# First version of a fused graph-aggregation and nibble-MLP kernel in direct Bass: on-chip counting sort of edges by source tile, row gather, one-hot matmul aggregation, then the layer-normed MLP

A Trainium2 kernel in raw Bass, reviewed for correctness before it was run.

## The reference

~~~python
import numpy as np
import jax
import jax.numpy as jnp
def _softmax(x, axis=-1):
    return jax.nn.softmax(x, axis=axis)
def _gelu(x):
    return jax.nn.gelu(x, approximate=True)
def _silu(x):
    return jax.nn.silu(x)
def _sigmoid(x):
    return jax.nn.sigmoid(x)
def _layernorm(x, axis=-1, eps=1e-05):
    m = jnp.mean(x, axis=axis, keepdims=True)
    v = jnp.var(x, axis=axis, keepdims=True)
    return (x - m) / jnp.sqrt(v + eps)
def _scatter_add(tgt, idx, src, axis=0):
    return tgt.at[idx].add(src)
def _segment_sum(src, seg, n):
    return jax.ops.segment_sum(src, seg, n)
kernel_name = 'mk_gnn_ffn_d1_gnn_r8_0d09bc'
def setup_inputs(seed: int=0):
    np.random.seed(seed)
    _w = jnp.asarray
    def _rec_inputs():
        import jax
        import jax.numpy as jnp
        _gk = jax.random.key(seed)
        x = -0.000125 + 0.9999 * jax.random.normal(jax.random.fold_in(_gk, 1), (8192, 512), jnp.float32)
        src = jax.random.randint(jax.random.fold_in(_gk, 2), (131072,), 0, 8192, jnp.int32)
        dst = jax.random.randint(jax.random.fold_in(_gk, 3), (131072,), 0, 8192, jnp.int32)
        _o = jnp.argsort(dst, stable=True)
        src = src[_o]
        dst = dst[_o]
        edge_weight = jax.random.uniform(jax.random.fold_in(_gk, 12), (131072,), jnp.float32, 0.0, 0.999998)
        return (x, src, dst, edge_weight)
    x, src, dst, edge_weight = _rec_inputs()
    def _L0_gnn_setup():
        import jax, jax.numpy as jnp
        import numpy as np
        N_NODES = 8192
        N_EDGES = 65536
        FEAT_DIM = 512
        EMBED_DIM = 512
        key = jax.random.key(seed)
        k1, k2, k3, k4, k5 = jax.random.split(key, 5)
        x = jax.random.normal(k1, (N_NODES, FEAT_DIM), dtype=jnp.float32)
        limit = float(np.sqrt(6.0 / (EMBED_DIM + FEAT_DIM)))
        weight = jax.random.uniform(k2, (EMBED_DIM, FEAT_DIM), dtype=jnp.float32, minval=-limit, maxval=limit)
        row = jax.random.randint(k3, (N_EDGES,), 0, N_NODES, dtype=jnp.int64)
        col = jax.random.randint(k4, (N_EDGES,), 0, N_NODES, dtype=jnp.int64)
        vals = jax.random.uniform(k5, (N_EDGES,), dtype=jnp.float32)
        return {'x': x, 'weight': weight, 'row': row, 'col': col, 'vals': vals}
    _L0_gnn_all = _L0_gnn_setup()
    _L0_gnn_in = {k: v for k, v in _L0_gnn_all.items() if k in ('weight',)}
    del _L0_gnn_all
    def _L0_ffn_setup():
        import jax, jax.numpy as jnp
        import numpy as np
        MARK_AX = 0
        OP_MUL = 1
        OPCODE_BASE = 2
        ALU_LO, ALU_HI = (64, 80)
        AX_CARRY_LO, AX_CARRY_HI = (96, 112)
        OUTPUT_LO, OUTPUT_HI = (128, 144)
        NIB_A, NIB_B, RESULT, OP_START = (0, 1, 2, 3)
        GE_DIM = 160
        N_POS = 8
        N_LAYERS = 7
        OPCODE = 27
        def _decode_nibble(x16):
            return jnp.argmax(x16 > 0.5, axis=-1).astype(x16.dtype)
        key = jax.random.key(seed)
        k1, k2, k3 = jax.random.split(key, 3)
        x_bd = jax.random.uniform(k1, (4, 1024, 512), dtype=jnp.float32)
        W = jax.random.normal(k2, (N_LAYERS, GE_DIM, GE_DIM), dtype=jnp.float32) * 0.05
        b = jax.random.normal(k3, (N_LAYERS, GE_DIM), dtype=jnp.float32) * 0.01
        return {'x_bd': x_bd, 'W': W, 'b': b}
    _L0_ffn_all = _L0_ffn_setup()
    _L0_ffn_in = {k: v for k, v in _L0_ffn_all.items() if k in ('W', 'b')}
    del _L0_ffn_all
    return {'x': x, 'src': src, 'dst': dst, 'edge_weight': edge_weight, 'L0_gnn_weight': _L0_gnn_in['weight'], 'L0_ffn_W': _L0_ffn_in['W'], 'L0_ffn_b': _L0_ffn_in['b']}
def reference(x, src, dst, edge_weight, L0_gnn_weight, L0_ffn_W, L0_ffn_b):
    import jax
    import jax.numpy as jnp
    def _L0_gnn_ref(x, weight, row, col, vals):
        import jax, jax.numpy as jnp
        import numpy as np
        N_NODES = 8192
        N_EDGES = 65536
        FEAT_DIM = 512
        EMBED_DIM = 512
        h = jnp.einsum('nf,ef->ne', x, weight)
        msgs = vals[:, None] * h[col]
        out = jax.ops.segment_sum(msgs, row, num_segments=N_NODES)
        return out
    def _L0_ffn_ref(x_bd, W, b):
        import jax, jax.numpy as jnp
        import numpy as np
        MARK_AX = 0
        OP_MUL = 1
        OPCODE_BASE = 2
        ALU_LO, ALU_HI = (64, 80)
        AX_CARRY_LO, AX_CARRY_HI = (96, 112)
        OUTPUT_LO, OUTPUT_HI = (128, 144)
        NIB_A, NIB_B, RESULT, OP_START = (0, 1, 2, 3)
        GE_DIM = 160
        N_POS = 8
        N_LAYERS = 7
        OPCODE = 27
        def _decode_nibble(x16):
            return jnp.argmax(x16 > 0.5, axis=-1).astype(x16.dtype)
        B, S, D = x_bd.shape
        mask = (x_bd[..., MARK_AX] >= 0.5) & (x_bd[..., OP_MUL] >= 0.5)
        a_lo = _decode_nibble(x_bd[..., ALU_LO:ALU_LO + 16])
        a_hi = _decode_nibble(x_bd[..., ALU_HI:ALU_HI + 16])
        b_lo = _decode_nibble(x_bd[..., AX_CARRY_LO:AX_CARRY_LO + 16])
        b_hi = _decode_nibble(x_bd[..., AX_CARRY_HI:AX_CARRY_HI + 16])
        op_val = x_bd[..., OPCODE_BASE + OPCODE]
        x_ge = jnp.zeros((B, S, N_POS, GE_DIM), dtype=x_bd.dtype)
        x_ge = x_ge.at[..., 0, NIB_A].set(a_lo)
        x_ge = x_ge.at[..., 1, NIB_A].set(a_hi)
        x_ge = x_ge.at[..., 0, NIB_B].set(b_lo)
        x_ge = x_ge.at[..., 1, NIB_B].set(b_hi)
        x_ge = x_ge.at[..., :, OP_START + OPCODE].set(op_val[..., None])
        h = x_ge
        for i in range(N_LAYERS):
            h = jnp.einsum('bspd,ed->bspe', h, W[i]) + b[i]
            if i < N_LAYERS - 1:
                h = jax.nn.relu(h)
        res_lo = jnp.clip(jnp.round(h[..., 0, RESULT]), 0, 15).astype(jnp.int32)
        res_hi = jnp.clip(jnp.round(h[..., 1, RESULT]), 0, 15).astype(jnp.int32)
        m = mask[..., None].astype(x_bd.dtype)
        add_lo = 2.0 * jax.nn.one_hot(res_lo, 16, dtype=x_bd.dtype) * m
        add_hi = 2.0 * jax.nn.one_hot(res_hi, 16, dtype=x_bd.dtype) * m
        out = x_bd.at[..., OUTPUT_LO:OUTPUT_LO + 16].add(add_lo)
        out = out.at[..., OUTPUT_HI:OUTPUT_HI + 16].add(add_hi)
        return out
    x = x + _L0_gnn_ref(_layernorm(x, axis=-1), L0_gnn_weight, src, dst, edge_weight)
    x = x + _L0_ffn_ref(_layernorm(x, axis=-1)[None], L0_ffn_W, L0_ffn_b)[0]
    return x
_drawn_inputs = setup_inputs
def setup_inputs(seed=0):
    import zlib
    import numpy as np
    out = dict(_drawn_inputs(seed))
    spreads = {}
    factors = {}
    for name, (base, spread) in spreads.items():
        noise = np.random.default_rng([zlib.crc32(name.encode()), seed]).standard_normal(out[name].shape)
        drawn = base * np.exp(spread * noise) if base else spread * noise
        out[name] = jnp.asarray(drawn.astype(out[name].dtype))
    for name, factor in factors.items():
        out[name] = (out[name] * factor).astype(out[name].dtype)
    return out
~~~

## The kernel

A first version; none has passed the check yet.

The kernel sorts the edges on chip by 128-node source tile. It counts them, assigns every edge a rank, and scatters (dst, local row, weight) records into a padded DRAM table, while the layer norm and the h = LN(x)·Wᵀ rows are computed alongside. It then walks 1088 chunks of 128 edges, gathers rows of h, splits weight·row into two float32r parts, and sums them per node tile in four rotating PSUM banks with one-hot matmuls, adding each finished tile into the resident x. A last phase layer-norms x again, decodes the nibbles into five features, runs the seven-layer MLP for both positions, adds the masked one-hots and stores the result. Ordering is by hand-written semaphores with static or loop-derived thresholds, except that PE's wait on `s_aggfree` takes its threshold from a tile counter kept in a register.

~~~python
from contextlib import ExitStack
import concourse.bass as bass
from concourse import mybir
F32 = mybir.dt.float32
F32R = mybir.dt.float32r
I32 = mybir.dt.int32
BF16 = mybir.dt.bfloat16
ALU = mybir.AluOpType
ACT = mybir.ActivationFunctionType
AX_X = mybir.AxisListType.X
def gnn_ffn(nc, x, src, dst, edge_weight, gnn_w, ffn_w, ffn_b, out):
    P = 128
    N, D = x.shape
    E = src.shape[0]
    T = N // P
    COLS = E // P
    CHUNKS = COLS + T
    BLK = 16
    ROWS = CHUNKS * P
    KD = D // P
    REC = 3
    Q = 8
    S_ITERS = COLS // (4 * Q)
    RING = 8
    PART = 4
    AGG = 4
    LOADS = 8
    L, G = ffn_w.shape[0], ffn_w.shape[1]
    REM = G - P
    NT = 4
    GRP = T // NT
    MARK_AX, OP_MUL, OPVAL = 0, 1, 2 + 27
    IN_A, IN_B, IN_OP, RESULT = 0, 1, 3 + 27, 2
    NIB0, OUT0 = 64, 128
    EPS = 1e-5
    MAGIC = float(3 << 22)
    ZW = 272
    assert CHUNKS % (2 * BLK) == 0 and S_ITERS * 2 == T and REM == 32
    ctx = ExitStack()
    with ctx:
        def sb(name, shape, dt=F32):
            return ctx.enter_context(nc.sbuf_tensor(name, shape, dt))
        def sem(name):
            return ctx.enter_context(nc.semaphore(name))
        h_dram = nc.dram_tensor("h_rows", [N, D], F32, kind="Internal").ap()
        rec_dram = nc.dram_tensor("edge_records", [ROWS, REC], F32, kind="Internal").ap()
        x1 = sb("x1", [P, T, D])
        REGION = 12544
        region = sb("region", [P, REGION])
        at = [0]
        def carve(n, dt=F32):
            at[0] += n
            assert at[0] <= REGION, at[0]
            v = region[:, at[0] - n:at[0]]
            return v if dt == F32 else v.bitcast(dt)
        src_i = carve(COLS, I32)
        dst_i = carve(COLS, I32)
        weight = carve(COLS)
        tile_f = carve(COLS)
        local_i = carve(COLS, I32)
        w_load = carve(KD * D).rearrange("p (k f) -> p k f", k=KD)
        wT = carve(KD * D).rearrange("p (k f) -> p k f", k=KD)
        tail = carve(4 * D)
        xn = tail[:, 0:D]
        xnT = tail[:, D:2 * D].rearrange("p (k n) -> p k n", k=KD)
        h_out = tail[:, 2 * D:4 * D].rearrange("p (s f) -> p s f", s=2)
        junk = tail[:, 0:COLS].bitcast(BF16).rearrange("p (s t) -> p s t", s=2)
        is_first = tail[0:T, 0:CHUNKS]
        iota_c = carve(CHUNKS)[0:T, :]
        src_f = h_out.rearrange("p s f -> p (s f)")
        tile_i = w_load.rearrange("p k f -> p (k f)")[:, 0:COLS].bitcast(I32)
        gathered = region[:, 0:RING * D].rearrange("p (s f) -> p s f", s=RING)
        hi = sb("hi", [P, PART, D], F32R)
        lo = sb("lo", [P, PART, D], F32R)
        onehot = sb("onehot", [P, PART, P], F32R)
        at[0] = RING * D
        LH = L - 2
        fw_load = carve(LH * G).rearrange("p (l d) -> p l d", l=LH)
        fw_load_r = carve(LH * G)[0:REM, :].rearrange("p (l d) -> p l d", l=LH)
        fwT = carve(LH * G).rearrange("p (l e) -> p l e", l=LH)
        fwT_r = carve(LH * G)[0:2 * REM, :].rearrange("p (l e) -> p l e", l=LH)
        fw_in = carve(2 * G)[0:5, :].rearrange("p (s e) -> p s e", s=2)
        act_m = carve(4 * NT * P).rearrange("p (b s n) -> p b s n", b=2, s=2)
        act_r = carve(2 * NT * P)[0:2 * REM, :].rearrange("p (b n) -> p b n", b=2)
        feat = carve(NT * P)[0:5, :]
        nib = carve(NT * 4 * 16).rearrange("p (t g j) -> p t g j", t=NT, g=4)
        rev16 = carve(NT * 4 * 16).rearrange("p (t g j) -> p t g j", t=NT, g=4)
        hot = carve(NT * 2 * 16).rearrange("p (t s j) -> p t s j", t=NT, s=2)
        xn_f = region[:, 0:2 * NT * D].rearrange("p (b t f) -> p b t f", b=2, t=NT)
        iota_t = sb("iota_t", [P, T])
        iota_p = sb("iota_p", [P, P])
        ident = sb("ident", [P, P])
        before = sb("before", [P, P])
        ones = sb("ones", [P, P])
        zeros = sb("zeros", [P, ZW])
        below = sb("below", [P, T + 1])
        count = sb("count", [P, T])
        counter = sb("counter", [P, 2, T])
        hit = sb("hit", [P, 2, T])
        tot_i = sb("tot_i", [T, 2], I32)
        n_chunks = sb("n_chunks", [T, 2])
        first = sb("first", [T, 1])
        first_diag = sb("first_diag", [T, T])
        flags = sb("flags", [1, CHUNKS + 8], I32)
        rank_f = sb("rank_f", [P, 4 * Q])
        rank_i = sb("rank_i", [P, 4 * Q], I32)
        row_a = sb("row_a", [P, 4 * Q], I32)
        row_b = sb("row_b", [P, 4 * Q], I32)
        row_c = sb("row_c", [P, 4 * Q], I32)
        row = sb("row", [P, 4 * Q], I32)
        rec = sb("rec", [P, 4 * Q, REC])
        stats = sb("stats", [P, 6])
        mv = sb("mv", [P, 2])
        sd = sb("sd", [P, 1])
        rstd = sb("rstd", [P, 1])
        eps = sb("eps", [P, 1])
        meta = sb("meta", [P, 2, BLK, REC])
        f_stats = sb("f_stats", [P, NT, 6])
        f_mv = sb("f_mv", [P, NT, 2])
        f_sd = sb("f_sd", [P, NT])
        f_rstd = sb("f_rstd", [P, NT])
        f_mask = sb("f_mask", [P, 2, NT])
        f_top = sb("f_top", [P, NT, 4])
        f_val = sb("f_val", [P, NT, 4])
        f_in = sb("f_in", [P, NT, 5])
        f_res = sb("f_res", [P, 2, NT * 2])
        bias = sb("bias", [P, L - 1])
        bias_r = sb("bias_r", [2 * REM, L - 1])
        fw_out = sb("fw_out", [P, 1])
        fw_out_r = sb("fw_out_r", [2 * REM, 1])
        b_out = sb("b_out", [P, 1])
        psum = ctx.enter_context(nc.psum_tensor("psum", [P, 8 * D], F32))
        def bank(i, n=1):
            return psum[:, i * D:(i + n) * D]
        s_src, s_dst, s_wt, s_w = sem("src_loaded"), sem("dst_loaded"), sem("weight_loaded"), sem("w_loaded")
        s_x = [sem(f"x_loaded{i}") for i in range(LOADS)]
        s_fill = sem("records_cleared")
        s_const = sem("constants")
        s_v = sem("vector_steps")
        s_cnt = sem("counted")
        s_tot = sem("totals")
        s_nch = sem("chunks_per_tile")
        s_first = sem("first_chunks")
        s_diag = sem("first_diag_ready")
        s_base = sem("group_bases")
        s_isf = sem("is_first_ready")
        s_flagm = sem("flags_summed")
        s_flags = sem("flags_ready")
        s_wtr, s_wev = sem("w_transposed"), sem("w_evacuated")
        s_split = sem("edges_split")
        s_rank = sem("rank_steps")
        s_row = sem("rows_ready")
        s_rec = sem("records_ready")
        s_scat = [sem(f"scattered{q}") for q in range(4)]
        s_var, s_sd, s_xn = sem("variance"), sem("deviation"), sem("normalised")
        s_tr, s_tev, s_mm, s_hev = sem("transposed"), sem("xnT_ready"), sem("multiplied"), sem("h_evacuated")
        s_hst = [sem(f"h_stored{u}") for u in range(2)]
        s_meta = [sem(f"meta_loaded{u}") for u in range(2)]
        s_gat = [sem(f"rows_gathered{k}") for k in range(RING)]
        s_hi = sem("hi_ready")
        s_op = sem("operands_ready")
        s_done = sem("chunks_summed")
        s_aggfree = sem("agg_banks_free")
        s_x1 = sem("x1_ready")
        s_st = sem("ln_steps")
        s_conv = sem("row_steps")
        s_fw, s_fin, s_fb = sem("ffn_w_loaded"), sem("ffn_in_loaded"), sem("ffn_b_loaded")
        s_fz = sem("ffn_in_cleared")
        s_fwt, s_fwe = sem("ffn_w_transposed"), sem("ffn_w_evacuated")
        s_rev = sem("rev16_ready")
        s_ln = sem("ffn_ln_steps")
        s_fvar, s_fsd = sem("ffn_variance"), sem("ffn_deviation")
        s_feat, s_ftr, s_fte = sem("features_ready"), sem("features_transposed"), sem("features_evacuated")
        s_pr, s_p0, s_p1 = sem("rem_summed"), sem("main0_summed"), sem("main1_summed")
        s_ar, s_a0, s_a1 = sem("rem_ready"), sem("main0_ready"), sem("main1_ready")
        s_res, s_hot, s_y = sem("results_summed"), sem("one_hots_added"), sem("outputs_ready")
        s_out = [sem(f"stored{b}") for b in range(2)]
        block = ctx.enter_context(nc.Block())
        def plain(eng):
            eng.wait_ge(s_const, 7)
        @block.sync
        def _(sp):
            sp.dma_start(src_i, src.rearrange("(p t) -> p t", p=P)).then_inc(s_src, 16)
            sp.dma_start(dst_i, dst.rearrange("(p t) -> p t", p=P)).then_inc(s_dst, 16)
            sp.dma_start(weight, edge_weight.rearrange("(p t) -> p t", p=P)).then_inc(s_wt, 16)
            for i in range(LOADS):
                n = T // LOADS
                sp.dma_start(x1[:, i * n:(i + 1) * n, :],
                             x[i * n * P:(i + 1) * n * P, :].rearrange("(t p) f -> p t f", p=P)).then_inc(s_x[i], 16)
            sp.wait_ge(s_const, 7)
            for i in range(ROWS * REC // P // ZW):
                sp.dma_start(rec_dram.rearrange("(p r) c -> p (r c)", p=P)[:, i * ZW:(i + 1) * ZW],
                             zeros[:, :]).then_inc(s_fill, 16)
            sp.wait_ge(s_split, 4)
            sp.dma_start(w_load, gnn_w.rearrange("(k p) f -> p k f", p=P)).then_inc(s_w, 16)
            with sp.Fori(0, S_ITERS) as it:
                for u in range(2):
                    sp.wait_ge(s_hev, it * 2 + (u + 1))
                    sp.dma_start(h_dram[bass.ds((it * 2 + u) * P, P), :], h_out[:, u, :]).then_inc(s_hst[u], 16)
            for q in range(4):
                sp.wait_ge(s_scat[q], 16 * Q * S_ITERS)
            rec_v = rec_dram.rearrange("(b p k) c -> p b (k c)", p=P, k=BLK)
            for u in range(2):
                sp.dma_start(meta[:, u, :, :].rearrange("p k c -> p (k c)"), rec_v[:, u, :]).then_inc(s_meta[u], 16)
            sp.wait_ge(s_fz, 1)
            sp.dma_start(fw_load, ffn_w[1:L - 1, 0:P, :].rearrange("l e d -> e l d")).then_inc(s_fw, 16)
            sp.dma_start(fw_load_r, ffn_w[1:L - 1, P:G, :].rearrange("l e d -> e l d")).then_inc(s_fw, 16)
            with nc.allow_non_contiguous_dma(reason="columns of the first layer, and the biases: a few hundred words"):
                for r, s, c in ((0, 0, IN_A), (2, 0, IN_B), (4, 0, IN_OP), (1, 1, IN_A), (3, 1, IN_B), (4, 1, IN_OP)):
                    sp.dma_start(fw_in[r:r + 1, s, :], ffn_w[0:1, :, c]).then_inc(s_fin, 16)
                sp.dma_start(bias[:, :], ffn_b[0:L - 1, 0:P].rearrange("l e -> e l")).then_inc(s_fb, 16)
                for s in range(2):
                    sp.dma_start(bias_r[s * REM:(s + 1) * REM, :],
                                 ffn_b[0:L - 1, P:G].rearrange("l e -> e l")).then_inc(s_fb, 16)
                    sp.dma_start(fw_out_r[s * REM:(s + 1) * REM, :],
                                 ffn_w[L - 1, RESULT:RESULT + 1, P:G].rearrange("a e -> e a")).then_inc(s_fb, 16)
                sp.dma_start(fw_out[:, :], ffn_w[L - 1, RESULT:RESULT + 1, 0:P].rearrange("a e -> e a")).then_inc(s_fb, 16)
                sp.dma_start(b_out[:, :], ffn_b[L - 1:L, RESULT:RESULT + 1].to_broadcast([P, 1])).then_inc(s_fb, 16)
            with sp.Fori(1, CHUNKS // (2 * BLK)) as it:
                for u in range(2):
                    sp.wait_ge(s_op, it * (2 * BLK) + (RING + (u - 1) * BLK))
                    sp.dma_start(meta[:, u, :, :].rearrange("p k c -> p (k c)"),
                                 rec_v[:, bass.ds(it * 2 + u, 1), :]).then_inc(s_meta[u], 16)
            with sp.Fori(0, GRP // 2) as it:
                for b in range(2):
                    sp.wait_ge(s_y, it * 2 + (b + 1))
                    sp.dma_start(out[bass.ds((it * 2 + b) * NT * P, NT * P), :].rearrange("(t p) f -> p t f", p=P),
                                 xn_f[:, b, :, :]).then_inc(s_out[b], 16)
            for b in range(2):
                sp.wait_ge(s_out[b], 16 * (GRP // 2))
        @block.gpsimd
        def _(pool):
            pool.memset(zeros[:, :], 0.0).then_inc(s_const, 1)
            pool.iota(iota_t[:, :], [[1, T]], base=0, channel_multiplier=0,
                      allow_small_or_imprecise_dtypes=True).then_inc(s_const, 1)
            pool.iota(iota_p[:, :], [[1, P]], base=0, channel_multiplier=0,
                      allow_small_or_imprecise_dtypes=True).then_inc(s_const, 1)
            pool.iota(iota_c, [[1, CHUNKS]], base=0, channel_multiplier=0,
                      allow_small_or_imprecise_dtypes=True).then_inc(s_const, 1)
            pool.memset(ones[:, :], 1.0).then_inc(s_const, 1)
            pool.wait_ge(s_const, 5)
            pool.affine_select(out=before[:, :], in_=ones[:, :], compare_op=ALU.is_gt, fill=0.0, base=0,
                               pattern=[[1, P]], channel_multiplier=-1).then_inc(s_const, 1)
            pool.affine_select(out=ident[:, :], in_=ones[:, :], compare_op=ALU.is_equal, fill=0.0, base=0,
                               pattern=[[1, P]], channel_multiplier=-1).then_inc(s_const, 1)
            pool.wait_ge(s_fill, 16 * (ROWS * REC // P // ZW))
            with pool.Fori(0, S_ITERS) as it:
                for q in range(4):
                    plain(pool)
                    pool.wait_ge(s_row, it * 4 + (q + 1))
                    pool.wait_ge(s_rec, it * 4 + (q + 1))
                    for j in range(q * Q, q * Q + Q):
                        pool.indirect_dma_start(rec_dram, bass.IndirectOffsetOnAxis(ap=row[:, j:j + 1], axis=0),
                                                rec[:, j, :], None).then_inc(s_scat[q], 16)
            for u in range(2):
                pool.wait_ge(s_hst[u], 16 * S_ITERS)
            with pool.Fori(0, CHUNKS // (2 * BLK)) as it:
                for u in range(2):
                    for j in range(BLK):
                        plain(pool)
                        if j == 0:
                            pool.wait_ge(s_meta[u], it * 16 + 16)
                        pool.wait_ge(s_op, it * (2 * BLK) + (u * BLK + j + 1))
                        pool.indirect_dma_start(
                            gathered[:, j % RING, :], None, h_dram,
                            bass.IndirectOffsetOnAxis(ap=meta[:, u, j, 0:1].bitcast(I32), axis=0),
                        ).then_inc(s_gat[j % RING], 16)
            pool.wait_ge(s_fwe, 1)
            pool.iota(rev16.rearrange("p t g j -> p (t g) j"), [[0, NT * 4], [-1, 16]], base=16, channel_multiplier=0,
                      allow_small_or_imprecise_dtypes=True).then_inc(s_rev, 1)
            with pool.Fori(0, GRP // 2) as it:
                for b in range(2):
                    pool.wait_ge(s_hot, it * 2 + (b + 1))
                    pool.tensor_tensor(xn_f[:, b, :, :], xn_f[:, b, :, :], x1[:, bass.ds((it * 2 + b) * NT, NT), :],
                                       ALU.add).then_inc(s_y, 1)
        @block.scalar
        def _(act):
            act.preload_act_table(ACT.Sqrt)
            for k in range(KD):
                act.wait_ge(s_wtr, k + 1)
                act.activation(wT[:, k, :], bank(k), ACT.Copy).then_inc(s_wev, 1)
            act.wait_ge(s_split, 4)
            act.wait_ge(s_dst, 16)
            act.wait_ge(s_wt, 16)
            with act.Fori(0, S_ITERS) as it:
                for u in range(2):
                    for q in (2 * u, 2 * u + 1):
                        act.wait_ge(s_scat[q], it * (16 * Q))
                        c = bass.ds((it * 4 + q) * Q, Q)
                        r = rec[:, q * Q:(q + 1) * Q, :]
                        act.activation(r[:, :, 0].bitcast(I32), dst_i[:, c], ACT.Copy)
                        act.activation(r[:, :, 1], local_i[:, c], ACT.Copy)
                        act.activation(r[:, :, 2], weight[:, c], ACT.Copy).then_inc(s_rec, 1)
                    n = it * 2 + (u + 1)
                    act.wait_ge(s_var, n)
                    act.activation(sd[:, :], mv[:, 1:2], ACT.Sqrt, bias=eps[:, 0:1]).then_inc(s_sd, 1)
                    act.wait_ge(s_tr, n)
                    act.activation(xnT.rearrange("p k n -> p (k n)"), bank(4), ACT.Copy).then_inc(s_tev, 1)
                    act.wait_ge(s_mm, n)
                    act.wait_ge(s_hst[u], it * 16)
                    act.activation(h_out[:, u, :], bank(5), ACT.Copy).then_inc(s_hev, 1)
            act.wait_ge(s_fwt, 1)
            for l in range(LH):
                act.activation(fwT[:, l, :], psum[:, l * 512:l * 512 + G], ACT.Copy)
                act.activation(fwT_r[0:REM, l, :], psum[0:REM, l * 512 + 256:l * 512 + 256 + G], ACT.Copy)
                last = act.activation(fwT_r[REM:2 * REM, l, :], psum[0:REM, l * 512 + 256:l * 512 + 256 + G], ACT.Copy)
            last.then_inc(s_fwe, 1)
            with act.Fori(0, CHUNKS // RING) as it:
                for k in range(RING):
                    b = (it // 2) % 2
                    w = meta[:, bass.ds(b, 1), bass.ds((it % 2) * RING + k, 1), 2]
                    act.wait_ge(s_gat[k], it * 16 + 16)
                    act.wait_ge(s_done, it * RING + (k + 1))
                    act.activation(hi[:, k % PART, :], gathered[:, k, :], ACT.Copy,
                                   scale=w.rearrange("p a b -> p (a b)")).then_inc(s_hi, 1)
            act.wait_ge(s_fb, 16 * 7)
            with act.Fori(0, GRP // 2) as it:
                for b in range(2):
                    g = it * 2 + b
                    act.wait_ge(s_fvar, g + 1)
                    act.activation(f_sd[:, :], f_mv[:, :, 1], ACT.Sqrt, bias=eps[:, 0:1]).then_inc(s_fsd, 1)
                    act.wait_ge(s_ftr, g + 1)
                    act.activation(feat, bank(6)[0:5, :], ACT.Copy).then_inc(s_fte, 1)
                    for l in range(L - 1):
                        act.wait_ge(s_pr, g * (L - 1) + (l + 1))
                        act.activation(act_r[:, l % 2, :], bank(3 * (l % 2) + 2)[0:2 * REM, :], ACT.Relu,
                                       bias=bias_r[:, l:l + 1]).then_inc(s_ar, 1)
                        act.wait_ge(s_p0, g * (L - 1) + (l + 1))
                        act.activation(act_m[:, l % 2, 0, :], bank(3 * (l % 2)), ACT.Relu,
                                       bias=bias[:, l:l + 1]).then_inc(s_a0, 1)
        @block.vector
        def _(dve):
            steps = [0]
            def step(ins):
                steps[0] += 1
                ins.then_inc(s_v, 1)
                dve.wait_ge(s_v, steps[0])
            dve.memset(eps[:, :], EPS)
            dve.memset(below[:, 0:1], 0.0)
            dve.memset(below[:, T:T + 1], float(COLS))
            step(dve.memset(flags[:, :], 0))
            dve.wait_ge(s_src, 16)
            dve.tensor_copy(src_f, src_i).then_inc(s_split, 1)
            dve.tensor_scalar(tile_i, src_i, 7, None, ALU.arith_shift_right).then_inc(s_split, 1)
            dve.tensor_scalar(local_i, src_i, P - 1, None, ALU.bitwise_and).then_inc(s_split, 1)
            dve.wait_ge(s_split, 2)
            dve.tensor_copy(tile_f, tile_i).then_inc(s_split, 1)
            for b in range(1, T):
                if b >= 3:
                    dve.wait_ge(s_cnt, b - 2)
                dve.tensor_scalar(junk[:, b % 2, :], src_f, float(b * P), None, ALU.is_lt, ALU.add,
                                  accum_out=below[:, b:b + 1]).then_inc(s_cnt, 1)
            dve.wait_ge(s_cnt, T - 1)
            dve.tensor_tensor(count[:, :], below[:, 1:T + 1], below[:, 0:T], ALU.subtract).then_inc(s_cnt, 1)
            dve.wait_ge(s_tot, 1)
            step(dve.tensor_scalar(tot_i[:, 0:1], bank(6)[0:T, 0:1], float(P - 1), None, ALU.add))
            step(dve.tensor_scalar(tot_i[:, 1:2], tot_i[:, 0:1], 7, None, ALU.arith_shift_right))
            dve.tensor_scalar(n_chunks[:, 0:1], tot_i[:, 1:2], 1.0, None, ALU.max).then_inc(s_nch, 1)
            dve.wait_ge(s_first, 1)
            step(dve.tensor_copy(first[:, :], bank(6)[0:T, 64:65]))
            dve.tensor_scalar(first_diag[:, :], ident[0:T, 0:T], first[:, 0:1], float(P),
                              ALU.mult, ALU.mult).then_inc(s_diag, 1)
            dve.tensor_scalar(is_first, iota_c, first[:, 0:1], None, ALU.is_equal).then_inc(s_isf, 1)
            dve.wait_ge(s_base, 1)
            step(dve.tensor_copy(counter[:, 0, :], bank(7)[:, 0:T]))
            dve.wait_ge(s_flagm, 1)
            dve.tensor_copy(flags[:, 2:CHUNKS + 1], psum[0:1, 1:CHUNKS]).then_inc(s_flags, 1)
            dve.wait_ge(s_flags, 1)
            dve.wait_ge(s_split, 4)
            for i in range(LOADS):
                dve.wait_ge(s_x[i], 16)
            with dve.Fori(0, S_ITERS) as it:
                for u in range(2):
                    for q in (2 * u, 2 * u + 1):
                        for j in range(Q):
                            a, b = j % 2, 1 - j % 2
                            t = tile_f[:, bass.ds(it * (4 * Q) + (q * Q + j), 1)]
                            dve.wait_ge(s_rank, it * (8 * Q) + 2 * (q * Q + j))
                            dve.scalar_tensor_tensor(hit[:, a, :], iota_t[:, :], t, counter[:, a, :], ALU.is_equal,
                                                     ALU.mult, accum_out=rank_f[:, q * Q + j:q * Q + j + 1]
                                                     ).then_inc(s_rank, 1)
                            dve.scalar_tensor_tensor(counter[:, b, :], iota_t[:, :], t, counter[:, a, :],
                                                     ALU.is_equal, ALU.add).then_inc(s_rank, 1)
                        s = slice(q * Q, (q + 1) * Q)
                        dve.wait_ge(s_rank, it * (8 * Q) + 2 * (q + 1) * Q)
                        base = (it * 4 + q) * 5
                        dve.tensor_copy(rank_i[:, s], rank_f[:, s]).then_inc(s_conv, 1)
                        dve.wait_ge(s_conv, base + 1)
                        dve.tensor_scalar(row_a[:, s], rank_i[:, s], P - 1, 4, ALU.bitwise_and,
                                          ALU.logical_shift_left).then_inc(s_conv, 1)
                        dve.tensor_scalar(row_b[:, s], rank_i[:, s], 7, BLK - 1, ALU.arith_shift_right,
                                          ALU.bitwise_and).then_inc(s_conv, 1)
                        dve.tensor_scalar(row_c[:, s], rank_i[:, s], ~(BLK * P - 1), None,
                                          ALU.bitwise_and).then_inc(s_conv, 1)
                        dve.wait_ge(s_conv, base + 4)
                        dve.tensor_tensor(row_a[:, s], row_a[:, s], row_b[:, s], ALU.bitwise_or).then_inc(s_conv, 1)
                        dve.wait_ge(s_conv, base + 5)
                        dve.wait_ge(s_scat[q], it * (16 * Q))
                        dve.tensor_tensor(row[:, s], row_a[:, s], row_c[:, s], ALU.bitwise_or).then_inc(s_row, 1)
                    n = it * 2 + u
                    dve.bn_stats(stats[:, :], x1[:, bass.ds(n, 1), :].rearrange("p a f -> p (a f)")).then_inc(s_st, 1)
                    plain(dve)
                    dve.wait_ge(s_st, n * 2 + 1)
                    dve.bn_aggr(mv[:, :], stats[:, :]).then_inc(s_var, 1)
                    dve.wait_ge(s_sd, n + 1)
                    dve.reciprocal(rstd[:, :], sd[:, :]).then_inc(s_st, 1)
                    dve.wait_ge(s_st, n * 2 + 2)
                    dve.wait_ge(s_tr, n)
                    dve.tensor_scalar(xn, x1[:, bass.ds(n, 1), :].rearrange("p a f -> p (a f)"), mv[:, 0:1],
                                      rstd[:, 0:1], ALU.subtract, ALU.mult).then_inc(s_xn, 1)
                    dve.wait_ge(s_xn, n + 1)
            dve.wait_ge(s_tr, T)
            dve.wait_ge(s_tev, T)
            dve.memset(hit[:, 0, 0:1], 0.0).then_inc(s_op, RING)
            dve.memset(hit[:, 1, 0:1], 0.0).then_inc(s_aggfree, AGG)
            dve.wait_ge(s_hst[0], 16 * S_ITERS)
            dve.wait_ge(s_hst[1], 16 * S_ITERS)
            dve.memset(fw_in, 0.0).then_inc(s_fz, 1)
            def add_tile(n):
                a = x1[:, bass.ds(n, 1), :].rearrange("p a f -> p (a f)")
                dve.tensor_tensor(a, psum[:, bass.ds((n % AGG) * D, D)], a, ALU.add).then_inc(s_aggfree, 1)
            with ExitStack() as regs:
                mark = [regs.enter_context(dve.register(f"vmark{k}")) for k in range(RING)]
                tile = regs.enter_context(dve.register("vtile"))
                dve.reg_mov(tile, 0)
                with dve.Fori(0, CHUNKS // RING) as it:
                    dve.reg_load(mark, flags[0:1, bass.ds(it * RING, RING)])
                    for k in range(RING):
                        c = it * RING + k
                        b, j = (it // 2) % 2, (it % 2) * RING + k
                        m = meta[:, bass.ds(b, 1), bass.ds(j, 1), :].rearrange("p a b c -> p (a b c)")
                        dve.wait_ge(s_hi, c + 1)
                        dve.wait_ge(s_done, c + 1)
                        dve.scalar_tensor_tensor(lo[:, k % PART, :], gathered[:, k, :], m[:, 2:3],
                                                 hi[:, k % PART, :].bitcast(F32), ALU.mult, ALU.subtract)
                        dve.tensor_scalar(onehot[:, k % PART, :], iota_p[:, :], m[:, 1:2], None,
                                          ALU.is_equal).then_inc(s_op, 1)
                        with dve.If_ne(mark[k], 0):
                            dve.wait_ge(s_done, c + (PART - 1))
                            add_tile(dve.snap(tile, min_val=0, max_val=T - 1))
                            dve.reg_add(tile, tile, 1)
                dve.reg_load(mark[0], flags[0:1, CHUNKS:CHUNKS + 1])
                dve.wait_ge(s_done, CHUNKS + PART)
                with dve.If_ne(mark[0], 0):
                    add_tile(dve.snap(tile, min_val=0, max_val=T - 1))
            a = x1[:, T - 1, :]
            dve.tensor_tensor(a, bank((T - 1) % AGG), a, ALU.add).then_inc(s_x1, 1)
            dve.wait_ge(s_x1, 1)
            dve.wait_ge(s_rev, 1)
            dve.wait_ge(s_fb, 16 * 7)
            with dve.Fori(0, GRP // 2) as it:
                for b in range(2):
                    g = it * 2 + b
                    xg = xn_f[:, b, :, :]
                    seq = [0]
                    STEPS = 16
                    def done(ins):
                        seq[0] += 1
                        ins.then_inc(s_ln, 1)
                        dve.wait_ge(s_ln, g * STEPS + seq[0])
                    for i in range(NT):
                        last = dve.bn_stats(f_stats[:, i, :], x1[:, bass.ds(g * NT + i, 1), :].rearrange("p a f -> p (a f)"))
                    plain(dve)
                    done(last)
                    for i in range(NT):
                        last = dve.bn_aggr(f_mv[:, i, :], f_stats[:, i, :])
                    last.then_inc(s_fvar, 1)
                    dve.wait_ge(s_fsd, g + 1)
                    done(dve.reciprocal(f_rstd[:, :], f_sd[:, :]))
                    dve.wait_ge(s_out[b], it * 16)
                    for i in range(NT):
                        last = dve.tensor_scalar(xg[:, i, :], x1[:, bass.ds(g * NT + i, 1), :].rearrange("p a f -> p (a f)"),
                                                 f_mv[:, i, 0:1], f_rstd[:, i:i + 1], ALU.subtract, ALU.mult)
                    done(last)
                    done(dve.scalar_tensor_tensor(nib.rearrange("p t g j -> p t (g j)"), xg[:, :, NIB0:NIB0 + 64], 0.5,
                                                  rev16.rearrange("p t g j -> p t (g j)"), ALU.is_gt, ALU.mult))
                    done(dve.tensor_reduce(f_top[:, :, :], nib, AX_X, ALU.max))
                    done(dve.tensor_scalar(f_val[:, :, :], f_top[:, :, :], -1.0, 16.0, ALU.mult, ALU.add))
                    dve.tensor_copy(f_in[:, :, 4:5], xg[:, :, OPVAL:OPVAL + 1])
                    dve.scalar_tensor_tensor(f_in[:, :, 0:4], f_top[:, :, :], 0.0, f_val[:, :, :], ALU.is_gt,
                                             ALU.mult).then_inc(s_feat, 1)
                    done(dve.tensor_scalar(f_mask[:, 0, :], xg[:, :, MARK_AX], 0.5, 2.0, ALU.is_ge, ALU.mult))
                    done(dve.scalar_tensor_tensor(f_mask[:, 1, :], xg[:, :, OP_MUL], 0.5, f_mask[:, 0, :],
                                                  ALU.is_ge, ALU.mult))
                    for l in range(L - 1):
                        dve.wait_ge(s_p1, g * (L - 1) + (l + 1))
                        dve.tensor_scalar(act_m[:, l % 2, 1, :], bank(3 * (l % 2) + 1), bias[:, l:l + 1], 0.0,
                                          ALU.add, ALU.max).then_inc(s_a1, 1)
                    dve.wait_ge(s_res, g + 1)
                    done(dve.tensor_scalar(f_res[:, 0, :], bank(7)[:, 0:2 * NT], b_out[:, 0:1], MAGIC, ALU.add, ALU.add))
                    done(dve.tensor_scalar(f_res[:, 1, :], f_res[:, 0, :], MAGIC, 0.0, ALU.subtract, ALU.max))
                    done(dve.tensor_scalar(f_res[:, 0, :], f_res[:, 1, :], 15.0, None, ALU.min))
                    done(dve.tensor_tensor(hot.rearrange("p t s j -> p (t s) j"),
                                           iota_p[:, 0:16].unsqueeze(1).to_broadcast([P, 2 * NT, 16]),
                                           f_res[:, 0, :].unsqueeze(2).to_broadcast([P, 2 * NT, 16]), ALU.is_equal))
                    done(dve.tensor_tensor(hot.rearrange("p t s j -> p t (s j)"), hot.rearrange("p t s j -> p t (s j)"),
                                           f_mask[:, 1, :].unsqueeze(2).to_broadcast([P, NT, 32]), ALU.mult))
                    dve.tensor_tensor(xg[:, :, OUT0:OUT0 + 32], xg[:, :, OUT0:OUT0 + 32],
                                      hot.rearrange("p t s j -> p t (s j)"), ALU.add).then_inc(s_hot, 1)
                    while seq[0] < STEPS - 1:
                        done(dve.tensor_copy(sd[:, 0:1], eps[:, 0:1]))
                    done(dve.tensor_copy(sd[:, 0:1], eps[:, 0:1]))
        @block.tensor
        def _(pe):
            pe.wait_ge(s_const, 7)
            pe.wait_ge(s_w, 16)
            for k in range(KD):
                for j in range(KD):
                    last = pe.transpose(bank(k)[:, j * P:(j + 1) * P], w_load[:, j, k * P:(k + 1) * P], ident[:, :])
                last.then_inc(s_wtr, 1)
            pe.wait_ge(s_cnt, T)
            pe.matmul(bank(6)[0:T, 0:1], count[:, :], ones[:, 0:1], start=True, stop=True).then_inc(s_tot, 1)
            pe.wait_ge(s_nch, 1)
            pe.matmul(bank(6)[0:T, 64:65], before[0:T, 0:T], n_chunks[:, 0:1], start=True, stop=True).then_inc(s_first, 1)
            pe.wait_ge(s_diag, 1)
            pe.matmul(bank(7)[:, 0:T], before[:, :], count[:, :], start=True, stop=False)
            pe.matmul(bank(7)[:, 0:T], ones[0:T, :], first_diag[:, :], start=False, stop=True).then_inc(s_base, 1)
            pe.wait_ge(s_isf, 1)
            pe.wait_ge(s_wev, KD)
            for c in range(0, CHUNKS, D):
                e = min(CHUNKS, c + D)
                last = pe.matmul(psum[0:1, c:e], ones[0:T, 0:1], is_first[:, c:e], start=True, stop=True)
            last.then_inc(s_flagm, 1)
            with pe.Fori(0, T) as n:
                pe.wait_ge(s_xn, n + 1)
                for k in range(KD):
                    last = pe.transpose(bank(4)[:, k * P:(k + 1) * P], xn[:, k * P:(k + 1) * P], ident[:, :])
                last.then_inc(s_tr, 1)
                pe.wait_ge(s_tev, n + 1)
                for k in range(KD):
                    last = pe.matmul(bank(5), xnT[:, k, :], wT[:, k, :], start=(k == 0), stop=(k == KD - 1))
                last.then_inc(s_mm, 1)
            pe.wait_ge(s_flags, 1)
            pe.wait_ge(s_hev, T)
            pe.wait_ge(s_fw, 32)
            for l in range(LH):
                o = l * 512
                pe.transpose(psum[:, o:o + P], fw_load[:, l, 0:P], ident[:, :])
                pe.transpose(psum[:, o + P:o + G], fw_load_r[:, l, 0:P], ident[0:REM, 0:REM])
                pe.transpose(psum[0:REM, o + 256:o + 256 + P], fw_load[:, l, P:G], ident[:, :])
                last = pe.transpose(psum[0:REM, o + 256 + P:o + 256 + G], fw_load_r[:, l, P:G], ident[0:REM, 0:REM])
            last.then_inc(s_fwt, 1)
            pe.wait_ge(s_fwe, 1)
            for i in range(2):
                last = pe.matmul(bank(0)[:, i * 256:(i + 1) * 256], ident[:, :], zeros[:, 0:256], start=(i == 0),
                                 stop=True, skip_group_check=True)
            last.then_inc(s_done, PART)
            with ExitStack() as regs:
                mark = [regs.enter_context(pe.register(f"pmark{k}")) for k in range(RING)]
                tile = regs.enter_context(pe.register("ptile"))
                at_bank = regs.enter_context(pe.register("pbank"))
                pe.reg_mov(tile, 0)
                pe.reg_mov(at_bank, 0)
                def summed():
                    return psum[:, bass.ds(pe.snap(at_bank, min_val=0, max_val=(AGG - 1) * D), D)]
                with pe.Fori(0, CHUNKS // RING) as it:
                    pe.reg_load(mark, flags[0:1, bass.ds(it * RING + 1, RING)])
                    for k in range(RING):
                        s = k % PART
                        pe.wait_ge(s_op, it * RING + (RING + k + 1))
                        with pe.If_ne(mark[k], 0):
                            pe.reg_add(tile, tile, 1)
                            n = pe.snap(tile, min_val=0, max_val=T - 1)
                            pe.wait_ge(s_aggfree, n + 1)
                            pe.reg_mov(at_bank, (n % AGG) * D)
                            pe.matmul(summed(), onehot[:, s, :], hi[:, s, :], start=True, stop=True,
                                      skip_group_check=True)
                        with pe.Else():
                            pe.matmul(summed(), onehot[:, s, :], hi[:, s, :], start=False, stop=True,
                                      skip_group_check=True)
                        pe.matmul(summed(), onehot[:, s, :], lo[:, s, :], start=False, stop=True,
                                  skip_group_check=True).then_inc(s_done, 1)
            pe.wait_ge(s_x1, 1)
            pe.wait_ge(s_fin, 16 * 6)
            pe.wait_ge(s_fb, 16 * 7)
            with pe.Fori(0, GRP) as g:
                pe.wait_ge(s_feat, g + 1)
                for i in range(NT):
                    last = pe.transpose(bank(6)[0:5, i * P:(i + 1) * P], f_in[:, i, :], ident[:, :])
                last.then_inc(s_ftr, 1)
                plain(pe)
                pe.wait_ge(s_fte, g + 1)
                for l in range(L - 1):
                    o = 3 * (l % 2)
                    if l:
                        pe.wait_ge(s_ar, g * (L - 1) + l)
                        pe.wait_ge(s_a0, g * (L - 1) + l)
                    for out_rows in (slice(P, G), slice(0, P)):
                        for s in range(2):
                            if l and s and out_rows.start:
                                pe.wait_ge(s_a1, g * (L - 1) + l)
                            r = slice(s * REM, (s + 1) * REM)
                            to = bank(o + 2)[r, :] if out_rows.start else bank(o + s)
                            if l == 0:
                                last = pe.matmul(to, fw_in[:, s, out_rows], feat, start=True, stop=True)
                            else:
                                pe.matmul(to, fwT[:, l - 1, out_rows], act_m[:, (l - 1) % 2, s, :],
                                          start=True, stop=False)
                                last = pe.matmul(to, fwT_r[r, l - 1, out_rows], act_r[r, (l - 1) % 2, :],
                                                 start=False, stop=True)
                            if out_rows.start == 0:
                                last.then_inc((s_p0, s_p1)[s], 1)
                            elif s:
                                last.then_inc(s_pr, 1)
                pe.wait_ge(s_ar, (g + 1) * (L - 1))
                pe.wait_ge(s_a0, (g + 1) * (L - 1))
                pe.wait_ge(s_a1, (g + 1) * (L - 1))
                b = (L - 2) % 2
                for i in range(NT):
                    for s in range(2):
                        to = bank(7)[:, i * 2 + s:i * 2 + s + 1]
                        n = slice(i * P, (i + 1) * P)
                        r = slice(s * REM, (s + 1) * REM)
                        pe.matmul(to, act_m[:, b, s, n], fw_out[:, :], start=True, stop=False)
                        last = pe.matmul(to, act_r[r, b, n], fw_out_r[r, :], start=False, stop=True)
                last.then_inc(s_res, 1)
_INS = ["x", "src", "dst", "edge_weight", "L0_gnn_weight", "L0_ffn_W", "L0_ffn_b"]
def kernel(**inputs):
    import numpy as _np
    import concourse.bacc as _bacc
    from concourse import mybir as _mybir
    from concourse.bass_utils import run_bass_kernel_spmd as _run
    nc = _bacc.Bacc("TRN2", target_bir_lowering=False, num_devices=1)
    arrays, args = {}, []
    for name in _INS:
        a = _np.ascontiguousarray(inputs[name])
        arrays[f"in_{name}"] = a
        args.append(nc.dram_tensor(f"in_{name}", a.shape, _mybir.dt.from_np(a.dtype), kind="ExternalInput").ap())
    args.append(nc.dram_tensor("out_0", inputs["x"].shape, _mybir.dt.float32, kind="ExternalOutput").ap())
    gnn_ffn(nc, *args)
    r = _run(nc, [arrays], core_ids=[0])
    return r.results[0]["out_0"]
~~~

## The check

The check is the build for the chip, then a run in the instruction-level simulator with its race detector on. The run must end, and the outputs must be finite and agree with the reference within bounds. The ways it can end:

A. it passes
B. a data race: two accesses to the same memory (SBUF, PSUM or DRAM) that nothing orders, a PSUM bank conflict among them
C. a semaphore race: a wait that different increments can meet, or an increment or clear that is not ordered with a wait and can change what the wait sees
D. deadlock or hang: instructions wait on each other for ever, whether the build finds the cycle, the simulator stops, or the run times out
E. NaN or inf turns up in an output or on the way
F. wrong values: finite, but they differ from the reference by more than the check allows
G. a read of memory that was never written or still holds another tile's data, or an access out of bounds
H. the build refuses the kernel: no space, an operand or instruction that the hardware rules do not allow, or a check of the builder such as low-precision accumulation
I. the chip stops the program with an error

## The review, before the run

Sizes: T=64, COLS=1024, CHUNKS=1088, S_ITERS=32, RING=8, PART=4, AGG=4, GRP=16.

**Space.** The first carving of `region` ends at 12352 and the second at 11840, both under 12544. All SBUF tensors sum to about 211.4 KB per partition, and to about 211.8 KB with 32-byte padding. The SBUF page of the Trainium skill gives roughly 208 KiB (212,992 bytes) usable. It fits, narrowly.

**Sort.** `before` is 1 where j>p, so bank 7 holds 128·first[t] plus the counts of lower partitions. Each column adds one to `counter`, so ranks are unique. The row formula (p·16+k inside a 2048-row block) matches `"(b p k) c -> p b (k c)"`. Every tile gets at least one chunk, and at most one that is partly filled or empty, so 1088 chunks suffice. Padding records are zero-filled (12 DMAs, `s_fill` 192): index 0, weight 0.

**Scatter buffers.** `row` and `rec` are rewritten only after `s_scat[q]` reaches it·128, which is all eight DMAs of the previous trip. Concurrent scatters hit distinct rows. A detector that took the whole table as the footprint would complain.

**Reuse of `region`.**
- `is_first` lies over `junk` and part of `src_f`. Both are finished by `s_cnt`, and `xn` is written only after `s_flagm`.
- `gathered` covers `dst_i`, `weight` and `tile_f`. Pool waits for all of `s_hst` (hence ACT's last copy) and for `s_op` (DVE past its loop).
- `fw_in` and the FFN loads lie over `wT`, `local_i` and `w_load`. They wait for `s_hst`, then `s_fz`.

**h pipeline.** Bank 5 for tile n+1 is written after `s_tev` n+2. That copy follows the `h_out` copy of tile n on ACT's in-order queue. `h_out[u]` waits for `s_hst[u]`.

**Chunk ring.**
- Gather c waits for `s_op` ≥ c+1. With the initial 8, chunk c−8 is consumed.
- `hi`, `lo` and `onehot` wait for `s_done` ≥ c+1. With the initial 4, chunk c−4 is multiplied.
- `meta[u]` reload waits for it·32−8 (u=0) or it·32+8 (u=1). That is exactly the last chunk of the block being replaced.
- Each `s_gat[k]` and `s_meta[u]` has one DMA in flight, so no wait can be met by the wrong increment.

**Tile switch.** PE reads `flags[c+1]` and DVE reads `flags[c]`, so DVE evacuates one chunk later. Its wait `c + (PART - 1)` means chunk c−2 is done, the last chunk of the closed tile. PE's next tile is in another bank, and `s_aggfree` ≥ n+1 means tile n−4 has left its bank. DVE has already passed that add before it makes chunk c's operands, so there is no cycle. A boundary at chunk 1087 is covered by `flags[CHUNKS]`, and tile 63 is added last.

**Written bits.** The two zero matmuls set bank 0 (start only on the first). Every later tile opens with start=True over all 512 columns.

**MLP.** Layers alternate banks 0–2 and 3–5. PE waits for `s_ar`, `s_a0` and `s_a1` of layer l−1 before the matmuls that need them, and for all three at the end of g. `act_m` and `act_r` slots are rewritten only after the next layer's sums. The remainder operands at partitions 32–63 match in lhsT and rhs. In bank 7 each start/stop pair finishes before the next start clears bits. `done` is called 16 times per g. `f_in` is rewritten only after `s_res`. `xn_f[b]` waits for `s_out[b]`.

**Numerics.** 16−j under max gives the first true index, and zero when none is true. The 1.5·2²³ constant rounds to nearest even. MLP outputs are far below 0.5 at this weight scale, so tiny LN differences do not move the rounded result. The hi/lo split keeps the sums near fp32.

**Builder doubts.** Three forms cannot be closed from the code:
- register-offset `[P,1]` scalars (`t`, `m[:, 2:3]`, `w`);
- the DMA from a `[P,1,48]` slice into `[P,48]`;
- increments of 4 and 8 on compute instructions.

Least trusted: the record scatters and the dynamic scalar operands. The wait arithmetic closes everywhere it was worked out.

A 0.53, B 0.12, C 0.03, D 0.06, E 0.02, F 0.07, G 0.03, H 0.12, I 0.02

Forecast: A

## The result

The version failed with a data race.

~~~text
PsumBankConflict: PSUM bank conflict (core 0): PE WRITE(psum) and the earlier PE WRITE(psum) both use PSUM bank 7, partitions 0-31, and nothing orders them: the earlier instruction is PE instruction #2783 and engine PE is only synchronized with PE instructions through #2781. PSUM collision: two Tensor Engine matmuls from different row tiles (stationary operands at SBUF partitions 0 and 32, tiling mode 32x128) write the same PSUM bank quadrant (partitions 0-127 and 0-127) without ordering. The PE array runs different row tiles of one tiling mode concurrently; on trn2 this is NRT error 1004 (PSUM_COLLISION) at 4 or more fp32 columns per matmul and silently wrong sums at 1-2 columns. Order the two with a semaphore wait, or put them on different banks. (neuron-cc's scheduler fences such pairs, in a pass concourse does not run; Tile serializes the accesses to each PSUM bank.)
Prior Instruction I-2936 :  PE Matmult out=[dt.float32@psum_set+3584:[[4096, 128], [1, 1]]] in=[dt.float32@fw_out_r_set:[[1, 32], [1, 1]], dt.float32@region_set+10176:[[12544, 32], [1, 128]]] start_tensor_calc=False stop_tensor_calc=True tile_size=(32, 128) tile_position=(0, 0) 
Current Instruction I-2938 :  PE Matmult out=[dt.float32@psum_set+3585:[[4096, 128], [1, 1]]] in=[dt.float32@fw_out_r_set+32:[[1, 32], [1, 1]], dt.float32@region_set+411584:[[12544, 32], [1, 128]]] start_tensor_calc=False stop_tensor_calc=True tile_size=(32, 128) tile_position=(32, 0) 
~~~

## The repair

A later version passed the same check. Against the failing version:

~~~diff
--- before.py
+++ after.py
@@ -176,8 +176,17 @@
         s_res, s_hot, s_y = sem("results_summed"), sem("one_hots_added"), sem("outputs_ready")
         s_out = [sem(f"stored{b}") for b in range(2)]
         block = ctx.enter_context(nc.Block())
-        def plain(eng):
+        def wait_apart(eng, *waits):
+            for _, register, step_by in waits:
+                eng.reg_add(register, register, step_by)
             eng.wait_ge(s_const, 7)
+            for semaphore, register, _ in waits:
+                eng.wait_ge(semaphore, register)
+        def counters(eng, *names):
+            found = [ctx.enter_context(eng.register(name)) for name in names]
+            for register in found:
+                eng.reg_mov(register, 0)
+            return found
         @block.sync
         def _(sp):
             sp.dma_start(src_i, src.rearrange("(p t) -> p t", p=P)).then_inc(s_src, 16)
@@ -244,23 +253,21 @@
             pool.affine_select(out=ident[:, :], in_=ones[:, :], compare_op=ALU.is_equal, fill=0.0, base=0,
                                pattern=[[1, P]], channel_multiplier=-1).then_inc(s_const, 1)
             pool.wait_ge(s_fill, 16 * (ROWS * REC // P // ZW))
-            with pool.Fori(0, S_ITERS) as it:
+            quarters, quarters_too = counters(pool, "rows_wanted", "records_wanted")
+            with pool.Fori(0, S_ITERS):
                 for q in range(4):
-                    plain(pool)
-                    pool.wait_ge(s_row, it * 4 + (q + 1))
-                    pool.wait_ge(s_rec, it * 4 + (q + 1))
+                    wait_apart(pool, (s_row, quarters, 1), (s_rec, quarters_too, 1))
                     for j in range(q * Q, q * Q + Q):
                         pool.indirect_dma_start(rec_dram, bass.IndirectOffsetOnAxis(ap=row[:, j:j + 1], axis=0),
                                                 rec[:, j, :], None).then_inc(s_scat[q], 16)
             for u in range(2):
                 pool.wait_ge(s_hst[u], 16 * S_ITERS)
-            with pool.Fori(0, CHUNKS // (2 * BLK)) as it:
+            slots, *blocks = counters(pool, "slots_wanted", "even_block_wanted", "odd_block_wanted")
+            with pool.Fori(0, CHUNKS // (2 * BLK)):
                 for u in range(2):
                     for j in range(BLK):
-                        plain(pool)
-                        if j == 0:
-                            pool.wait_ge(s_meta[u], it * 16 + 16)
-                        pool.wait_ge(s_op, it * (2 * BLK) + (u * BLK + j + 1))
+                        loaded = [(s_meta[u], blocks[u], 16)] if j == 0 else []
+                        wait_apart(pool, (s_op, slots, 1), *loaded)
                         pool.indirect_dma_start(
                             gathered[:, j % RING, :], None, h_dram,
                             bass.IndirectOffsetOnAxis(ap=meta[:, u, j, 0:1].bitcast(I32), axis=0),
@@ -369,6 +376,7 @@
             dve.wait_ge(s_split, 4)
             for i in range(LOADS):
                 dve.wait_ge(s_x[i], 16)
+            ln_wanted, = counters(dve, "ln_steps_wanted")
             with dve.Fori(0, S_ITERS) as it:
                 for u in range(2):
                     for q in (2 * u, 2 * u + 1):
@@ -399,8 +407,8 @@
                         dve.tensor_tensor(row[:, s], row_a[:, s], row_c[:, s], ALU.bitwise_or).then_inc(s_row, 1)
                     n = it * 2 + u
                     dve.bn_stats(stats[:, :], x1[:, bass.ds(n, 1), :].rearrange("p a f -> p (a f)")).then_inc(s_st, 1)
-                    plain(dve)
-                    dve.wait_ge(s_st, n * 2 + 1)
+                    dve.reg_mov(ln_wanted, n * 2)
+                    wait_apart(dve, (s_st, ln_wanted, 1))
                     dve.bn_aggr(mv[:, :], stats[:, :]).then_inc(s_var, 1)
                     dve.wait_ge(s_sd, n + 1)
                     dve.reciprocal(rstd[:, :], sd[:, :]).then_inc(s_st, 1)
@@ -460,8 +468,10 @@
                         dve.wait_ge(s_ln, g * STEPS + seq[0])
                     for i in range(NT):
                         last = dve.bn_stats(f_stats[:, i, :], x1[:, bass.ds(g * NT + i, 1), :].rearrange("p a f -> p (a f)"))
-                    plain(dve)
-                    done(last)
+                    seq[0] += 1
+                    last.then_inc(s_ln, 1)
+                    dve.reg_mov(ln_wanted, g * STEPS)
+                    wait_apart(dve, (s_ln, ln_wanted, seq[0]))
                     for i in range(NT):
                         last = dve.bn_aggr(f_mv[:, i, :], f_stats[:, i, :])
                     last.then_inc(s_fvar, 1)
@@ -487,7 +497,10 @@
                         dve.tensor_scalar(act_m[:, l % 2, 1, :], bank(3 * (l % 2) + 1), bias[:, l:l + 1], 0.0,
                                           ALU.add, ALU.max).then_inc(s_a1, 1)
                     dve.wait_ge(s_res, g + 1)
-                    done(dve.tensor_scalar(f_res[:, 0, :], bank(7)[:, 0:2 * NT], b_out[:, 0:1], MAGIC, ALU.add, ALU.add))
+                    for s in range(2):
+                        last = dve.tensor_scalar(f_res[:, 0, s:2 * NT:2], bank(7 - s)[:, 0:NT], b_out[:, 0:1], MAGIC,
+                                                 ALU.add, ALU.add)
+                    done(last)
                     done(dve.tensor_scalar(f_res[:, 1, :], f_res[:, 0, :], MAGIC, 0.0, ALU.subtract, ALU.max))
                     done(dve.tensor_scalar(f_res[:, 0, :], f_res[:, 1, :], 15.0, None, ALU.min))
                     done(dve.tensor_tensor(hot.rearrange("p t s j -> p (t s) j"),
@@ -573,13 +586,13 @@
             pe.wait_ge(s_x1, 1)
             pe.wait_ge(s_fin, 16 * 6)
             pe.wait_ge(s_fb, 16 * 7)
+            features, = counters(pe, "features_wanted")
             with pe.Fori(0, GRP) as g:
                 pe.wait_ge(s_feat, g + 1)
                 for i in range(NT):
                     last = pe.transpose(bank(6)[0:5, i * P:(i + 1) * P], f_in[:, i, :], ident[:, :])
                 last.then_inc(s_ftr, 1)
-                plain(pe)
-                pe.wait_ge(s_fte, g + 1)
+                wait_apart(pe, (s_fte, features, 1))
                 for l in range(L - 1):
                     o = 3 * (l % 2)
                     if l:
@@ -608,7 +621,7 @@
                 b = (L - 2) % 2
                 for i in range(NT):
                     for s in range(2):
-                        to = bank(7)[:, i * 2 + s:i * 2 + s + 1]
+                        to = bank(7 - s)[:, i:i + 1]
                         n = slice(i * P, (i + 1) * P)
                         r = slice(s * REM, (s + 1) * REM)
                         pe.matmul(to, act_m[:, b, s, n], fw_out[:, :], start=True, stop=False)
~~~

## Why

**The fault.** It lies in the last layer of the MLP, at the end of the PE loop over `g`. Both positions send their sums to one bank:

`to = bank(7)[:, i * 2 + s:i * 2 + s + 1]`

The remainder of the contraction, 32 rows, is taken from partitions that depend on the position:

`r = slice(s * REM, (s + 1) * REM)`
`last = pe.matmul(to, act_r[r, b, n], fw_out_r[r, :], start=False, stop=True)`

With `REM` = 32, position 0 has its stationary operand at partitions 0–31 and position 1 at 32–63. These are two row tiles of the PE array, (0, 0) and (32, 0) in the tool's text. The TensorE page of the Trainium skill says that the row of the tile follows from where the operands start in SBUF, and that matmuls on different row tiles run concurrently. Each output covers all 128 partitions of bank 7, so both tiles write every quadrant. Different columns do not help, because the conflict is over bank and quadrant.

**Reading the message.** Bank 7 begins at column 7·512 = 3584, so outputs 3584 and 3585 are `i` = 0 with `s` = 0 and `s` = 1. The stationary addresses agree. `act_r` starts at 9664 in `region`, and `b` = (7−2)%2 = 1 adds 512, giving 10176. Partition 32 adds 32·12544, giving 411584. The trip of `g` cannot be read from these addresses.

Before this block PE waits for counts of `s_ar`, `s_a0` and `s_a1` that ACT and DVE reach only after the last hidden layer is summed. That orders earlier PE work. Inside the block there is no wait. The report that PE is synchronised through #2781 while the prior write is #2783 fits this: only the full-height matmul for `i` = 0, `s` = 0 would lie between. A full-height matmul for `s` = 1 also stands between the two reported writes, and the detector does not count it as ordering.

The hidden layers after the first use the same two row tiles without conflict. There `s` also selects the output: `bank(o + 2)[r, :]` gives different quadrants and `bank(o + s)` different banks.

**The repair.** The line that removes the fault is `to = bank(7 - s)[:, i:i + 1]`. In this block the 32-row matmuls of row tile 0 now write only bank 7 and those of row tile 32 only bank 6. This is one of the two remedies that the tool offers, and it takes away the shared bank itself, so it is a cure.

The DVE hunk is its necessary partner. It reads `bank(7 - s)[:, 0:NT]` into `f_res[:, 0, s:2 * NT:2]`, which restores the interleaved order `hot` expects.

Bank 6 is free for this. PE waits for `s_fte`, so the feature transposes have been copied out. The next group's transposes wait for the next increment of `s_feat`, which DVE makes only after it has read the results.

**The rest of the diff.** `wait_apart` and `counters` replace `plain` and the loop-expression thresholds beside it by registers. The thresholds come out the same: `it * 4 + (q + 1)`, `n * 2 + 1`, `g + 1` and so on. None of these hunks touches the two reported writes.

**Not settled.** No run shows the bank change alone, so whether those register hunks were needed for the later pass is open. The bank change without them is not run. The failing run reports one fault, which does not rule out others behind it.

## On a chip

It may fail there too: the PSUM page of the Trainium skill reports, measured on trn2, that writes from different row tiles of one tiling mode into one bank and quadrant give silently wrong sums at 1–2 fp32 columns, and these matmuls write one column each. What is shown does not say whether the full-height matmul that stands between the two writes would keep them apart on silicon.

## The review in hindsight

The review missed the fault while looking at the right bank. The step that fell short is "In bank 7 each start/stop pair finishes before the next start clears bits." The run does not contradict it as a statement about written bits, but it took program order on PE as enough and tested only that rule. PE against PE was never examined as a bank conflict.

The other half of the fact was also in hand: "The remainder operands at partitions 32–63 match in lhsT and rhs." That checked alignment, but did not ask what a start at partition 32 means, namely a second row tile that can run beside the first.

Setting `r = slice(s * REM, (s + 1) * REM)` next to `to = bank(7)[:, i * 2 + s:i * 2 + s + 1]` would have shown it. `s` picks the row tile but only a column of the output, where the hidden layers let it pick a quadrant or a bank.

The one possible race report that the review named, beside its 0.12 on B, was over the scatter footprint. "Least trusted: the record scatters and the dynamic scalar operands" pointed away from the fault. Those forms, the `[P,1,48]` DMA and the increments of 4 and 8 all remain in the version that passed.

## What to carry to other kernels

Where matmuls contract fewer than 128 rows, list for each one the start partition of its stationary operand and the bank and quadrants of its output. Two different row tiles of one tiling mode may not write the same bank and quadrant without a semaphore wait for the first one's completion or an explicit drain between them, even in different columns and even in program order on one engine. Give each row tile its own bank or quadrant, and check the last, narrow layer as carefully as the wide ones. When an output moves to another bank, recheck that bank's other users and the order in which the reader collects the columns.
